# A change to a kernel

A Trainium2 kernel in Tile. Each change is traced through the code before it is run; then its result is given, and at the end why.

## The inputs

From the reference program:

~~~python
kernel_name = 'mk_gnn_resnorm_d4_gnn_r32_69cb88'
~~~

The reference program's inputs, by name, type and shape:

~~~text
x: float32 [3125, 128]
src: int32 [103125]
dst: int32 [103125]
edge_weight: float32 [103125]
L0_gnn_weight: float32 [128, 128]
L0_gnn_b: float32 [128]
L1_gnn_W: float32 [128, 128]
L1_gnn_att_src: float32 [4, 32]
L1_gnn_att_dst: float32 [4, 32]
L1_gnn_gat_bias: float32 [128]
L1_gnn_skip_W: float32 [128, 128]
L1_gnn_skip_b: float32 [128]
L1_gnn_ln_g: float32 [128]
L1_gnn_ln_b: float32 [128]
L2_gnn_Wq: float32 [128, 128]
L2_gnn_Wk: float32 [128, 128]
L2_gnn_Wv: float32 [128, 128]
L2_gnn_Wo: float32 [128, 128]
L3_gnn_w1_l: float32 [128, 256]
L3_gnn_w1_r: float32 [128, 256]
L3_gnn_b1: float32 [256]
L3_gnn_w2_l: float32 [256, 128]
L3_gnn_w2_r: float32 [256, 128]
L3_gnn_b2: float32 [128]
~~~

## The kernel

This version passes the check below. Parts that the changes do not touch are left out, as marked.

~~~python
from contextlib import ExitStack
import concourse.bass as bass
from concourse import mybir
from concourse.masks import make_identity
from concourse._compat import with_exitstack
F32 = mybir.dt.float32
BF16 = mybir.dt.bfloat16
I32 = mybir.dt.int32
AF = mybir.ActivationFunctionType
OP = mybir.AluOpType
AX = mybir.AxisListType
PSUM = bass.MemoryType.PSUM
P = 128
N = 3125
NB = 25
NP = NB * P
# ... lines 17 to 19 left out
G = 4
# ... lines 21 to 27 left out
EPS = 1e-5
# ... lines 29 to 32 left out
):
    nc = tc.nc
    cst = ctx.enter_context(tc.tile_pool(name="cst", bufs=1))
    dram = ctx.enter_context(tc.tile_pool(name="dram", bufs=1, space=bass.MemoryType.DRAM))
    table = dram.tile([NT, 2], F32, name="table")
    cd = dram.tile([NB, P, NP], F32, name="cd")
    ctd = dram.tile([NB, P, NP], F32, name="ctd")
    ident = cst.tile([P, P], F32, name="ident")
# ... lines 41 to 44 left out
    deg = cst.tile([P, NB], F32, name="deg")
# ... lines 46 to 53 left out
    def after_all(d, those):
        for e in those:
            info = mybir.DependencyInfo(mybir.DependencyClass.Sync, mybir.DependencyReason.DATA)
            tc.add_manual_dep(d.ins, e.ins.name, info, reason="additions to the table")
    with ExitStack() as st:
        ep = st.enter_context(tc.tile_pool(name="ep", bufs=1))
# ... lines 60 to 91 left out
        order = ep.tile([P, (2 * G - 1) * P], F32, name="order")
# ... lines 93 to 157 left out
    def copy(o, i):
        evac[0] ^= 1
        if evac[0]:
            nc.scalar.copy(o, i)
        else:
            nc.vector.tensor_copy(o, i)
    def transposed(ps, o, i):
        for b0, n in GB:
# ... lines 166 to 170 left out
        for b0, n in GB:
# ... lines 172 to 179 left out
        for b0, n in GB:
# ... lines 181 to 189 left out
    def layer_norm(o, i):
        with tc.tile_pool(name="ln", bufs=1) as lp:
            bs = lp.tile([P, NB, 6], F32, name="bs")
            mv = lp.tile([P, NB, 2], F32, name="mv")
# ... lines 194 to 197 left out
            sd = lp.tile([P, NB], F32, name="sd")
# ... lines 199 to 203 left out
    with ExitStack() as st:
        fp = st.enter_context(tc.tile_pool(name="fp0", bufs=1))
        cp = st.enter_context(tc.tile_pool(name="cp0", bufs=2))
# ... lines 207 to 213 left out
        for i in range(NB):
            cw = cp.tile([P, NP, 2], F32, name="cw")
# ... lines 216 to 226 left out
    with ExitStack() as st:
        lp = st.enter_context(tc.tile_pool(name="lp1", bufs=1))
        asr = lp.tile([P, H, NP], F32, name="asr")
        adc = lp.tile([P, NB, H], F32, name="adc")
        with tc.tile_pool(name="fp1", bufs=1) as fp, tc.tile_pool(name="ps1", bufs=4, space=PSUM) as ps:
# ... lines 232 to 248 left out
        cp = st.enter_context(tc.tile_pool(name="cp1", bufs=2))
        sp = st.enter_context(tc.tile_pool(name="sp1", bufs=3))
        ps = st.enter_context(tc.tile_pool(name="ps1b", bufs=4, space=PSUM))
        ap = st.enter_context(tc.tile_pool(name="ap1", bufs=2, space=PSUM))
        def counts(i):
            cc = cp.tile([P, NP], F32, name="cc")
            nc.sync.dma_start(cc, cd[i])
            own = cc[:, i * P : (i + 1) * P]
            nc.vector.tensor_tensor(own, own, ident, OP.add)
            no = cp.tile([P, NP], BF16, name="no")
            nc.gpsimd.tensor_scalar(no, cc, 0.0, -BIG, OP.is_equal, OP.mult)
            z = sp.tile([P, H], F32, name="z")
            return cc, no, z
# ... lines 262 to 317 left out
    scale = float(P) ** -0.5
    with ExitStack() as st:
        lp = st.enter_context(tc.tile_pool(name="lp2", bufs=1))
        qT = lp.tile([P, NP], F32, name="qT")
        kT = lp.tile([P, NP], F32, name="kT")
        with tc.tile_pool(name="fp2", bufs=1) as fp, tc.tile_pool(name="ps2", bufs=4, space=PSUM) as ps:
# ... lines 324 to 330 left out
        cp = st.enter_context(tc.tile_pool(name="cp2", bufs=2))
        sp = st.enter_context(tc.tile_pool(name="sp2", bufs=3))
# ... lines 333 to 335 left out
        for i in range(NB):
# ... lines 337 to 357 left out
            ct = cp.tile([P, NB, P], F32, name="ct")
            for b0, n in GB:
                tr = ps.tile([P, 512], F32, name="tr")
                for k in range(n):
                    nc.tensor.transpose(tr[:, k * P : (k + 1) * P], cc[:, (b0 + k) * P : (b0 + k + 1) * P], ident)
                copy(ct[:, b0 : b0 + n, :].rearrange("p b d -> p (b d)"), tr[:, : n * P])
            nc.sync.dma_start(ctd[:, :, i * P : (i + 1) * P].rearrange("b p d -> p b d"), ct)
            for b0, n in GB:
                tr = ps.tile([P, 512], F32, name="tr")
                for k in range(n):
                    nc.tensor.transpose(tr[:, k * P : (k + 1) * P], t[:, (b0 + k) * P : (b0 + k + 1) * P], ident)
                eT = sp.tile([P, 512], F32, name="eT")
                copy(eT[:, : n * P], tr[:, : n * P])
# ... lines 371 to 376 left out
    with ExitStack() as st:
        fp = st.enter_context(tc.tile_pool(name="fp3", bufs=1))
        cp = st.enter_context(tc.tile_pool(name="cp3", bufs=3))
# ... lines 380 to 382 left out
        nc.vector.tensor_scalar(rdeg, deg, 1.0, None, OP.max)
        nc.vector.reciprocal(rdeg, rdeg)
        rdr = fp.tile([P, NP], F32, name="rdr")
        for b0, n in GB:
            t = ps.tile([P, 512], F32, name="tr")
            for k in range(n):
                nc.tensor.transpose(t[:, k * P : (k + 1) * P], rdeg[:, b0 + k : b0 + k + 1].to_broadcast([P, P]), ident)
            copy(rdr[:, b0 * P : (b0 + n) * P], t[:, : n * P])
        def mean(o, i):
            acc = ap.tile([P, len(CH), 512], F32, name="acc")
            for b in range(NB):
                ct = cp.tile([P, NP], F32, name="ct")
                nc.sync.dma_start(ct, ctd[b])
                for k, (c, n) in enumerate(CH):
                    nc.tensor.matmul(acc[:, k, :n], i[:, b, :], ct[:, c : c + n], start=(b == 0), stop=(b == NB - 1))
            for k, (c, n) in enumerate(CH):
# ... lines 399 to 404 left out
        for f in range(2):
            for c, n in CH:
# ... lines 407 to 409 left out
                nc.scalar.activation(uT[:, f, c : c + n], t[:, :n], AF.Relu, bias=b1[:, f : f + 1])
        for b0, n in GB:
# ... lines 412 to 418 left out
            copy(nm[:, b0 : b0 + n, :].rearrange("p b d -> p (b d)"), t[:, : n * P])
        vT = fp.tile([P, NP], F32, name="vT")
        for c, n in CH:
# ... lines 422 to 424 left out
            copy(vT[:, c : c + n], t[:, :n])
        mean(aT, nm)
        nc.vector.tensor_tensor(aT, aT, vT, OP.add)
        nc.scalar.activation(aT, aT, AF.Sigmoid, bias=b2)
# ... lines 429 to 432 left out
ER = 816
EW = 256
WN = 5
NW = 640
NG = 5
BW = 16
# ... lines 439 to 444 stand in the diff
UP = 2.0**60
GM = 40.0
IG = [(0, 4), (4, 7), (11, 7), (18, 7)]
QG = [(0, 13), (13, 12)]
LN = N - (NB - 1) * P
GT = [(0, 4), (4, 4), (8, 4), (12, 4), (16, 4), (20, 2), (22, 2), (24, 1)]
# ... lines 451 to 455 left out
):
    nc = tc.nc
    cst = ctx.enter_context(tc.tile_pool(name="f_cst", bufs=1))
    dram = ctx.enter_context(tc.tile_pool(name="f_dram", bufs=1, space=bass.MemoryType.DRAM))
    td = dram.tile([P * ER // 16, 48], F32, name="td")
    ctd = dram.tile([NB, P, NP], BF16, name="f_ctd")
    wd = dram.tile([NP, NP], F32, name="wd")
    ident = cst.tile([P, P], F32, name="f_ident")
    make_identity(nc, ident)
    ident_b = cst.tile([P, P], BF16, name="ident_b")
    nc.vector.tensor_copy(ident_b, ident)
# ... lines 467 to 469 left out
    deg = cst.tile([P, NB], F32, name="f_deg")
    good = cst.tile([P, 4], F32, name="good")
    rr = [0]
    def copy(o, i):
        rr[0] ^= 1
        if rr[0]:
            nc.scalar.copy(o, i)
        else:
            nc.vector.tensor_copy(o, i)
    def load(name, ap, shape):
        t = cst.tile(shape, F32, name=name)
        with tc.issue_after(x_load.ins):
# ... lines 482 to 487 left out
    def split3(pool, o, i, shape, name, room=None):
        nc.scalar.copy(o(0), i)
        t = pool.tile(room or shape, F32, name=name + "1")[:, 0 : shape[1]]
        nc.vector.tensor_tensor(t, i, o(0), OP.subtract)
        nc.scalar.copy(o(1), t)
        u = pool.tile(room or shape, F32, name=name + "2")[:, 0 : shape[1]]
        nc.vector.tensor_tensor(u, t, o(1), OP.subtract)
        nc.scalar.copy(o(2), u)
    xw = cst.tile([P, NB, P], F32, name="f_xw")
    lp0 = ctx.enter_context(tc.tile_pool(name="f_lp0", bufs=2))
    zero = ctx.enter_context(ExitStack())
    zps = zero.enter_context(tc.tile_pool(name="f_zps", bufs=1, space=PSUM))
    front = ctx.enter_context(ExitStack())
    kp = front.enter_context(tc.tile_pool(name="kp", bufs=2))
    op_ = front.enter_context(tc.tile_pool(name="f_oh", bufs=2))
    of_ = front.enter_context(tc.tile_pool(name="f_of", bufs=6))
    ep = front.enter_context(tc.tile_pool(name="f_ep", bufs=1))
    cps = front.enter_context(tc.tile_pool(name="f_cps", bufs=3, space=PSUM))
    ramp = ep.tile([P, P], BF16, name="ramp")
    thr = ep.tile([P, NG], F32, name="thr")
    row_i = ep.tile([P, NG], I32, name="row_i")
    RR = ER // 16
    with ExitStack() as st:
        ea = st.enter_context(tc.tile_pool(name="f_ea", bufs=1))
        src_i = ea.tile([P, ER], I32, name="f_src_i")
        dst_i = ea.tile([P, ER], I32, name="f_dst_i")
# ... lines 514 to 516 left out
        for t, v, pad, eng in ((dst_i, dst, 8000, nc.sync), (src_i, src, 0, nc.scalar), (w_f, ew, 0, nc.sync)):
            nc.vector.memset(t[96:P, :], pad)
            body = v[0 : full * ER].rearrange("(p k) -> p k", k=ER)
            eng.dma_start(t[0:96, :], body[0:96, :])
            eng.dma_start(t[96:full, :], body[96:full, :])
            eng.dma_start(t[full : full + 1, 0:rest], v[full * ER : E].rearrange("(p k) -> p k", p=1))
        thr_i = ea.tile([P, NG], I32, name="thr_i")
        nc.gpsimd.iota(thr_i, pattern=[[P * KW, NG]], base=0, channel_multiplier=KW)
        thw_i = ea.tile([P, NW], I32, name="thw_i")
        nc.gpsimd.iota(thw_i, pattern=[[KW, NW]], base=0, channel_multiplier=0)
        base_i = ea.tile([P, 1], I32, name="base_i")
        nc.gpsimd.iota(base_i, pattern=[[0, 1]], base=0, channel_multiplier=RR)
        ramp_i = ea.tile([P, P], I32, name="f_ramp_i")
        nc.gpsimd.iota(ramp_i, pattern=[[1, P]], base=0, channel_multiplier=0)
        nc.vector.tensor_copy(thr, thr_i)
# ... lines 532 to 536 left out
        nc.vector.tensor_copy(diff[:, 0:1], ident[:, 0:1])
        nc.vector.tensor_tensor(diff[:, 1:], ident[:, 1:], ident[:, 0 : P - 1], OP.subtract)
        c_r = ea.tile([P, RR], I32, name="c_r")
        nc.vector.tensor_scalar(c_r, src_i.rearrange("p (a k) -> p a k", k=16)[:, :, 0], 7, None, OP.arith_shift_right)
        nc.vector.scalar_tensor_tensor(
            rk[:, 0:RR], dst_i.rearrange("p (a k) -> p a k", k=16)[:, :, 0], float(NB), c_r, OP.mult, OP.add
# ... lines 543 to 547 left out
        c_i = ea.tile([P, ER], I32, name="c_i")
        def rows(i):
            return i.rearrange("p (a k) -> p a k", k=16)
        dk = zps.tile([P, RR + 1], F32, name="dk", tag="acc0")
        nc.tensor.matmul(dk, diff, rk, start=True, stop=True)
        drk = ea.tile([P, RR + 1], F32, name="drk")
        nc.scalar.copy(drk, dk)
# ... lines 555 to 557 left out
        nc.vector.tensor_scalar(c_i, src_i, 7, None, OP.arith_shift_right)
        nc.vector.scalar_tensor_tensor(tab[:, :, 0, :], rows(dst_i), float(NB), rows(c_i), OP.mult, OP.add)
        nc.vector.scalar_tensor_tensor(tab[:, :, 1, :], rows(c_i), -float(P), rows(src_i), OP.mult, OP.add)
        nc.scalar.copy(tab[:, :, 2, :], rows(w_f))
        tdv = td.rearrange("(p a) k -> p (a k)", p=P)
        for h, eng in ((0, nc.sync), (64, nc.scalar)):
            eng.dma_start(tdv[h : h + 64, :], tab[h : h + 64].rearrange("p a t k -> p (a t k)"))
        less = ea.tile([P, NG, RR], F32, name="less")
        nc.vector.tensor_tensor(less, wr[:, :, 0:RR], thr[:, :, None].to_broadcast([P, NG, RR]), OP.is_lt)
        cnt = ea.tile([P, NG], F32, name="cnt")
        nc.vector.tensor_reduce(cnt, less, AX.X, OP.add)
        nc.vector.tensor_tensor(cnt, cnt, wr[:, :, RR], OP.add)
        nc.vector.tensor_scalar(cnt, cnt, 1.0, 0.0, OP.subtract, OP.max)
        nc.vector.tensor_scalar(row_i, cnt, float((P * ER - EW) // 16), None, OP.min)
        nc.vector.tensor_copy(ramp, ramp_i)
    egs = []
    for g in range(NG):
        eg = ep.tile([P, EW // 16, 3, 16], F32, name="eg", bufs=3)
        got = nc.gpsimd.indirect_dma_start(
            out=eg.rearrange("p a t k -> p (a t k)"), out_offset=None, in_=td,
            in_offset=bass.IndirectOffsetOnAxis(ap=row_i[:, g : g + 1], axis=0),
        )
        egs.append(eg)
        if g == 1:
            with tc.issue_after(got.ins):
                nc.gpsimd.memset(x[:, 0:1, 0:1], 0.0)
# ... lines 584 to 638 stand in the diff
    nc.gpsimd.memset(l0_br, 0.0)
    nc.scalar.dma_start(l0_br[0:1, :], l0_b.rearrange("(o k) -> o k", o=1))
    l1_wt = load("f_l1_wt", l1_w, [P, P])
    l1_swt = load("f_l1_swt", l1_sw, [P, P])
    gb_row = row("f_gb_row", l1_gb, P)
    sb_row = row("f_sb_row", l1_sb, P)
    g_row = row("f_g_row", l1_g, P)
# ... lines 646 to 648 left out
    for s, a in enumerate((l1_as, l1_ad)):
        for h in range(H):
            with tc.issue_after(x_load.ins):
# ... lines 652 to 655 left out
    wot = load("f_wo", l2_wo, [P, P])
    w1l = load("f_w1l", l3_w1l, [P, 2 * P])
    w1r = load("f_w1r", l3_w1r, [P, 2 * P])
    b1 = column("f_b1", l3_b1, 2 * P)
    w2l = load("f_w2l", l3_w2l.rearrange("(f p) d -> p f d", p=P), [P, 2, P])
    w2r = load("f_w2r", l3_w2r.rearrange("(f p) d -> p f d", p=P), [P, 2, P])
    b2 = row("f_b2", l3_b2, P)
# ... lines 663 to 668 stand in the diff
        for name, w in (("l1", l1_wt), ("q", wqt), ("k", wkt), ("v", wvt)):
            t = zps.tile([P, P], F32, name="trw", tag="acc3")
            nc.tensor.transpose(t, w, ident)
            tw[name] = ep.tile([P, P], F32, name="tw_" + name)
            nc.scalar.copy(tw[name], t)
        t = zps.tile([P, P], F32, name="trw", tag="acc3")
        nc.tensor.matmul(t[:, 0 : 2 * H], tw["l1"], att, start=True, stop=True)
        nc.scalar.copy(watt, t[:, 0 : 2 * H])
        t = zps.tile([P, P], F32, name="trw", tag="acc3")
        nc.tensor.matmul(t, tw["q"], tw["k"], start=True, stop=True)
        nc.scalar.copy(wyv[:, 0:P], t)
        t = zps.tile([P, P], F32, name="trw", tag="acc3")
        nc.tensor.matmul(t, tw["v"], wot, start=True, stop=True)
        nc.scalar.copy(wyv[:, P:], t)
    def xw_of(b0, n):
        t = zps.tile([P, 512], F32, name="trx", tag="acc0")
        for k in range(n):
            nc.tensor.transpose(t[:, k * P : (k + 1) * P], x[:, b0 + k, :], ident)
        xT = ep.tile([P, 512], F32, name="f_xTb", bufs=2)
        nc.scalar.copy(xT[:, : n * P], t[:, : n * P])
# ... lines 689 to 691 left out
        nc.scalar.copy(xw[:, b0 : b0 + n, :].rearrange("p b d -> p (b d)"), t[:, : n * P])
    def layer_norm(lp, o, i, blocks, scalar=False):
        b0, n = blocks
        bs = lp.tile([P, n, 6], F32, name="bs")
        mv = lp.tile([P, n, 2], F32, name="mv")
        for b in range(n):
            nc.vector.bn_stats(bs[:, b, :], i[:, b0 + b, :])
        for b in range(n):
            nc.vector.bn_aggr(mv[:, b, :], bs[:, b, :])
        sd = lp.tile([P, n], F32, name="sd")
        nc.vector.tensor_scalar(sd, mv[:, :, 1], EPS, None, OP.add)
        nc.scalar.activation(sd, sd, AF.Sqrt)
        nc.vector.reciprocal(sd, sd)
        if scalar:
            ms = lp.tile([P, n], F32, name="ms")
            nc.vector.scalar_tensor_tensor(ms, mv[:, :, 0], -1.0, sd, OP.mult, OP.mult)
            for b in range(n):
                nc.scalar.activation(
                    o[:, b0 + b, :], i[:, b0 + b, :], AF.Identity, bias=ms[:, b : b + 1], scale=sd[:, b : b + 1]
                )
            return
        for b in range(n):
            nc.vector.tensor_scalar(o[:, b0 + b, :], i[:, b0 + b, :], mv[:, b, 0:1], sd[:, b : b + 1], OP.subtract, OP.mult)
# ... lines 715 to 726 stand in the diff
            for j in range(h, h + m):
                todo.append(lambda j=j, a=cw[:, j - h, :]: nc.tensor.matmul(
                    accs[j // 4][:, j % 4, :], a, xw[:, i, :], start=False,
                    stop=(i == NB - 1 and (j % 4 == 3 or j == n - 1)), skip_group_check=True,
                ))
        return todo
# ... lines 733 to 755 stand in the diff
        def twos(k):
            k = k[:, b % 8, :, :, :].rearrange("p q w t -> p (q w) t")
            return k[:, :, None, :].to_broadcast([P, 2 * BW, P // 2, 2])
        def some(s):
            if b < NBT - 1:
                return [slice(0, 2 * BW if s < 2 else BW)]
            return [slice(0, LW)] + ([slice(BW, BW + LW)] if s < 2 else [])
        def packed(o, ww):
            return o[:, ww].rearrange("p w (a t) -> p w a t", t=2)
        for o, k in ((ohd, kd2), (ohc, kc2)):
            for ww in some(0):
                nc.vector.tensor_tensor(
                    packed(o, ww), twos(k)[:, ww],
                    ramp.rearrange("p (a t) -> p a t", t=2)[:, None, :, :].to_broadcast(
                        [P, ww.stop - ww.start, P // 2, 2]
                    ),
                    OP.is_equal,
                )
        wod = []
# ... lines 775 to 783 stand in the diff
                nc.scalar.activation(wod[2][:, BW + w, :], ohd[:, BW + w, :], AF.Copy, scale=w3[:, 1, at : at + 1])
# ... lines 785 to 803 stand in the diff
                nc.gpsimd.memset(cs[:, :, ((SB - 1) * BW + LW) * WN :], 0.0)
        ws = sp.tile([P, BW, P], F32, name="ws")
        for k in range(0, nw, 4):
            cp = cps.tile([P, 4, P], F32, name="cp", tag="cw")
            wp = cps.tile([P, 4, P], F32, name="wp", tag="cw")
            for j in range(4):
                for q in range(2):
                    w = q * BW + k + j
                    nc.tensor.matmul(
                        cp[:, j, 0:KW], ohd[:, w, :], ohc[:, w, 0:KW], start=(j == 0 and q == 0), stop=(j == 3 and q == 1),
                        skip_group_check=True,
                    )
            for j in range(4):
                for q in range(2):
                    w = q * BW + k + j
                    for s in range(3):
                        nc.tensor.matmul(
                            wp[:, j, :], ohc[:, w, :], wod[s][:, w, :], start=(j == 0 and q == 0 and s == 0),
                            stop=(j == 3 and q == 1 and s == 2), skip_group_check=True,
                        )
            i0 = (b % SB) * BW * WN + k * WN
            nc.scalar.copy(
                cs[:, :, i0 : i0 + 4 * WN].rearrange("p c (w i) -> p c w i", i=WN),
                cp[:, :, 0:KW].rearrange("p w (i c) -> p c w i", c=NB),
            )
# ... lines 829 to 851 stand in the diff
        if b == 2:
            products_of_weights()
# ... lines 854 to 869 stand in the diff
        t = ps.tile([P, 512], F32, name="tr", tag=tag)
        for k in range(n):
            nc.tensor.transpose(t[:, k * P : (k + 1) * P], x[:, b0 + k, :], ident)
        copy(xT[:, b0 * P : (b0 + n) * P], t[:, : n * P])
    lp = ctx.enter_context(tc.tile_pool(name="f_p12", bufs=1))
    xT = lp.tile([P, NP], F32, name="f_xT")
    self_ = lp.tile([P, NB, H, C + 1], F32, name="self_")
    vo = self_.rearrange("p b h c -> p b (h c)")
    nq = lp.tile([P, NB], F32, name="nq")
    nm = lp.tile([P, len(QG)], F32, name="f_nm")
# ... lines 880 to 885 left out
    def step():
        todo = [f for k, f in due if k <= now[0]]
        due[:] = [(k, f) for k, f in due if k > now[0]]
        for f in todo:
# ... lines 890 to 893 left out
    def highest(sp, v, n):
        t = bank()
        nc.tensor.transpose(t[0:n, 0:P], v, ident)
# ... lines 897 to 900 left out
        nc.vector.tensor_scalar(d, ident[:, 0:n], m[:, 0:1], None, OP.mult)
# ... lines 902 to 906 left out
    def norm1(sp, i, i0, n):
        bs = sp.tile([P, 13, 6], F32, name="bs1")[:, 0:n]
        mv = sp.tile([P, 13, 2], F32, name="mv1")[:, 0:n]
        for b in range(n):
            nc.vector.bn_stats(bs[:, b, :], i[:, i0 + b, :])
        for b in range(n):
            nc.vector.bn_aggr(mv[:, b, :], bs[:, b, :])
        sd = sp.tile([P, 13], F32, name="sd1")[:, 0:n]
        nc.vector.tensor_scalar(sd, mv[:, :, 1], EPS, None, OP.add)
        nc.scalar.activation(sd, sd, AF.Sqrt)
        return sp, mv, sd
    def norm2(state, o, i, i0, n):
        sp, mv, sd = state
        nc.vector.reciprocal(sd, sd)
        ms = sp.tile([P, 13], F32, name="ms1")[:, 0:n]
        nc.vector.scalar_tensor_tensor(ms, mv[:, :, 0], -1.0, sd, OP.mult, OP.mult)
        for b in range(n):
            nc.scalar.activation(
                o[:, i0 + b, :], i[:, i0 + b, :], AF.Identity, bias=ms[:, b : b + 1], scale=sd[:, b : b + 1]
            )
    def turn2(junk, b):
        t = bank()
        def one():
            nc.tensor.transpose(t[:, 0:P], x[:, b, :], ident)
            copy(xT[:, b * P : (b + 1) * P], t[:, 0:P])
# ... lines 932 to 936 left out
    def bound2(sp, q):
        i0, n = QG[q]
        mq = sp.tile([P, 1], F32, name="mq")
        nc.vector.tensor_reduce(mq, nq[:, i0 : i0 + n], AX.X, OP.max)
        d = highest(sp, mq, 1)
        def rest():
            mm = sp.tile([P, 1], F32, name="mm")
            spread(d, 1, mm)
            nc.scalar.activation(mm, mm, AF.Sqrt)
            nc.vector.tensor_scalar(nm[:, q : q + 1], mm, -1.0001, None, OP.mult)
        later(1, rest)
    def finish1(sp, g, gap):
        i0, n = IG[g]
        rs = r[:, i0 : i0 + n, :]
        xs = x[:, i0 : i0 + n, :]
# ... lines 952 to 980 left out
    with ExitStack() as st:
# ... lines 982 to 996 left out
        fp = st.enter_context(tc.tile_pool(name="f_fp1", bufs=2))
# ... lines 998 to 1003 left out
        for a, (b0, n) in zip(acc1, left):
# ... lines 1005 to 1086 left out
        cp = st.enter_context(tc.tile_pool(name="f_cp1", bufs=6))
        mp = st.enter_context(tc.tile_pool(name="f_mp1", bufs=8))
        dp = st.enter_context(tc.tile_pool(name="f_dp1", bufs=2))
        sp = st.enter_context(tc.tile_pool(name="f_sp1", bufs=2))
        for g, (b0, n) in enumerate(left):
# ... lines 1092 to 1113 left out
        def masks(g, hp, c):
            i0, n = IG[g]
# ... lines 1116 to 1122 left out
            ct = cp.tile([P, 7 * P], BF16, name="ct1")
            nc.sync.dma_start(ct[:, : n * P], ctd[c, :, i0 * P : (i0 + n) * P])
            ms = []
            for h in (hp, hp + 1):
                at = adrs[g, hp][:, h - hp, : n * P]
# ... lines 1128 to 1138 left out
        def products(acc, g, hp, c, k):
            ct, ms = ready_[g, hp, c]
            def out_(a, z):
                return acc[k][:, 0 : 2 * HW].rearrange("p (h s c) -> p h s c", s=3, c=PW)[:, :, :, a:z]
            nc.tensor.matmul(
                out_(F1, PW), ct[:, k * P : (k + 1) * P], vp[:, c, hp : hp + 2, :, 2 * F1 : V1],
                start=(c == 0), stop=False, skip_group_check=True,
            )
            for j in range(2):
                nc.tensor.matmul(
                    out_(0, 2 * F1)[:, j], ms[j][:, k * P : (k + 1) * P], vp[:, c, hp + j, :, 0 : 2 * F1],
                    start=False, stop=(c == NB - 1 and j == 1), skip_group_check=True,
# ... lines 1151 to 1157 left out
        def sums(acc, g, hp):
            i0, n = IG[g]
            pool = lp if (g, hp) == (len(IG) - 1, H - 2) else sp
# ... lines 1161 to 1167 left out
            fbb = [fb[:, s, i0 : i0 + n, hp : hp + 2, None].to_broadcast([P, n, 2, F1]) for s in range(2)]
# ... lines 1169 to 1171 left out
            nc.gpsimd.tensor_tensor(hi, hi, self_[:, i0 : i0 + n, hp : hp + 2, :], OP.add)
            if hp == 0:
                nc.gpsimd.tensor_copy(deg[:, i0 : i0 + n], nz[:, :, 0, 2 * F1])
            last = pool is lp
            def quotients():
                rz = pool.tile([P, 7, 2], F32, name="rz")[:, 0:n]
                nc.vector.tensor_scalar(rz, hi[:, :, :, C], 1e-38, None, OP.max)
                nc.vector.reciprocal(rz, rz)
# ... lines 1180 to 1182 left out
                rh = r[:, i0 : i0 + n, hp * C : (hp + 2) * C].rearrange("p b (h c) -> p b h c", c=C)
# ... lines 1184 to 1189 left out
        for x_, (g, hp, c) in enumerate(items):
            i0, n = IG[g]
            if (g, hp, c) == (1, 0, 0):
                zero.close()
# ... lines 1194 to 1201 left out
            if c == (2 if g else 0) and hp == (0 if g else H - 2):
                later(0, lambda: skips(i0, i0 + n))
# ... lines 1204 to 1213 left out
                    products(acc, g, hp, c, k)
            elif c == NB - 1:
                for k in range(n):
                    products(acc, g, hp, NB - 2, k)
                    products(acc, g, hp, NB - 1, k)
                sums(acc, g, hp)
# ... lines 1220 to 1226 stand in the diff
        o = p3.tile([P, n, 3, P], BF16, name=f"ip{g}")
        split3(lp, lambda s: o[:, :, s, :], i, [P, n, P], "is", [P, 4, P])
        return o
    scale = float(P) ** -0.5
    with ExitStack() as st:
        l2 = st.enter_context(tc.tile_pool(name="f_lp2", bufs=1))
        yT = l2.tile([P, NP], F32, name="yT")
        cp = st.enter_context(tc.tile_pool(name="f_cp2", bufs=3))
# ... lines 1235 to 1238 left out
        def turned_y(a, n):
            t = bank()
            nc.tensor.matmul(t[:, :n], wyv[:, 0:P], xT[:, a : a + n], start=True, stop=True)
            copy(yT[:, a : a + n], t[:, :n])
        def degrees():
            nc.vector.tensor_scalar(rdeg, deg, 1.0, None, OP.max)
            nc.vector.reciprocal(rdeg, rdeg)
            rd_ = dram.tile([NB, P], F32, name="rd_")
            t = bank()
            nc.tensor.transpose(t[0:NB, 0:P], rdeg, ident)
            rt = l2.tile([NB, P], F32, name="rt")
            nc.scalar.copy(rt, t[0:NB, 0:P])
# ... lines 1251 to 1255 left out
        def scores(q, c):
            i0, n = QG[q]
            w = min(n * P, N - i0 * P)
            ct = cp.tile([P, 13 * P], BF16, name="ct2")
            nc.sync.dma_start(ct[:, :w], ctd[c, :, i0 * P : i0 * P + w])
# ... lines 1261 to 1265 left out
            for a in range(0, w, m):
                s = ss.tile([P, 512], F32, name="s")
                nc.tensor.matmul(
                    s[:, :m], xT[:, c * P : (c + 1) * P], yT[:, i0 * P + a : i0 * P + a + m], start=True, stop=True
                )
                nc.scalar.activation(e[:, a : a + m], s[:, :m], AF.Exp, bias=nm[:, q : q + 1], scale=scale)
                nc.vector.tensor_tensor(e[:, a : a + m], e[:, a : a + m], ct[:, a : a + m], OP.mult)
            es[q, c] = e
        def products2(acc, q, c, k):
            nc.tensor.matmul(
                acc[k // 3][:, (k % 3) * (P + 1) : (k % 3 + 1) * (P + 1)], es[q, c][:, k * P : (k + 1) * P],
                vo[:, c, 0 : P + 1], start=(c == 0 and k % 3 == 0),
                stop=(c == NB - 1 and (k % 3 == 2 or k == QG[q][1] - 1)), skip_group_check=True,
            )
        def finish2(q):
            i0, n = QG[q]
            halves = [(i0, n // 2), (i0 + n // 2, n - n // 2)]
# ... lines 1283 to 1286 left out
            def two(h):
# ... lines 1288 to 1290 left out
                elif q == 0:
# ... lines 1292 to 1300 left out
        acc = None
        for x_, (q, c) in enumerate(items):
            i0, n = QG[q]
            if c == 0:
                acc = [ap.tile([P, 512], F32, name=f"acc2_{k}") for k in range((n + 2) // 3)]
            step()
# ... lines 1307 to 1313 stand in the diff
            if x_ + 1 < len(items):
                scores(*items[x_ + 1])
            if c < NB - 2:
                for k in range(n):
                    products2(acc, q, c, k)
            elif c == NB - 1:
# ... lines 1320 to 1324 left out
                for k0 in range(0, n, 3):
# ... lines 1326 to 1329 left out
                    nc.vector.reciprocal(z[:, 0:m], z[:, 0:m])
                    for j in range(m):
                        b = i0 + k0 + j
# ... lines 1333 to 1339 left out
    with ExitStack() as st:
        fp = st.enter_context(tc.tile_pool(name="f_fp3", bufs=1))
        cp = st.enter_context(tc.tile_pool(name="f_cp3", bufs=HB + 1))
        lp = st.enter_context(tc.tile_pool(name="f_lp3", bufs=2))
# ... lines 1344 to 1349 left out
        for g in range(3, len(GB)):
            b0, n = GB[g]
            ips[g] = in_parts(lp, g, x[:, b0 : b0 + n, :])
        def counts(b):
            ct = cp.tile([P, NP], BF16, name="ct3")
            nc.sync.dma_start(ct, ctd[b])
            return ct
        acc = [ap.tile([P, 512], F32, name=f"acc3_{k}") for k in range(len(CN))]
        def add1(ct, b, k):
            c, n = CN[k]
            for s in range(3):
                done = nc.tensor.matmul(
                    acc[k][:, :n], ips[b // 4][:, b % 4, s, :], ct[:, c : c + n], start=(b == 0 and s == 0),
                    stop=(b == NB - 1 and s == 2),
# ... lines 1364 to 1370 stand in the diff
                with tc.issue_after(done.ins):
                    turned(ps, xT, *GB[(b - 3) // 2])
            if b == 18:
                sd = fp.tile([P, 1], F32, name="f_sumdeg")
                nc.vector.tensor_reduce(sd, deg, AX.X, OP.add)
                t = ps.tile([P, 512], F32, name="tr")
                nc.tensor.matmul(t[:, 0:1], ones, sd, start=True, stop=True)
                nc.vector.tensor_scalar(good[:, 2:3], t[:, 0:1], float(E), None, OP.is_equal)
# ... lines 1379 to 1381 left out
        last = {b: counts(b) for b in range(NB - HB, NB)}
        ups = {}
        def hidden(k):
            c, n = CN[k]
            for f in range(2):
# ... lines 1387 to 1389 left out
                nc.scalar.activation(uT[:, f, c : c + n], t[:, :n], AF.Relu, bias=b1[:, f : f + 1])
# ... lines 1391 to 1399 left out
        def around(g):
            ups[g] = in_parts(lp, g, second(ap.tile([P, 512], F32, name=f"acc3_{g}"), g, w2l))
# ... lines 1402 to 1418 left out
        acc = [ap.tile([P, 4, P], F32, name=f"acc3_{g}") for g in range(len(GT) - 1)]
        acc.append(ps.tile([P, 4, P], F32, name="acc3_end", tag="tr"))
        def add2(ct, b, g):
            b0, n = GT[g]
            for j in range(n):
                for s in range(3):
                    nc.tensor.matmul(
                        acc[g][:, j, :], ct[:, (b0 + j) * P : (b0 + j + 1) * P], ups[b // 4][:, b % 4, s, :],
                        start=(b == 0 and s == 0 and j == 0), stop=(b == NB - 1 and s == 2 and j == n - 1),
                        skip_group_check=True,
                    )
        for b in range(NB - HB):
            ct = counts(b)
            for g in range(len(GT)):
                add2(ct, b, g)
        last = {b: counts(b) for b in range(NB - HB, NB)}
        mv = fp.tile([P, NB, 2], F32, name="mv3")
        sg = {}
        def sigmoid(g):
            b0, n = GT[g]
            t = lp.tile([P, 4, P], F32, name="t3")[:, 0:n]
            for j in range(n):
                nc.vector.scalar_tensor_tensor(
                    t[:, j, :], acc[g][:, j, :], rdeg[:, b0 + j : b0 + j + 1], v[:, b0 + j, :], OP.mult, OP.add
# ... lines 1443 to 1495 stand in the diff
    fl = ctx.enter_context(tc.tile_pool(name="fl", bufs=1))
    flag = fl.tile([1, 1], I32, name="flag")
    fast_path(tc, flag, *args)
    ok = nc.values_load(flag[0:1, 0:1], min_val=0, max_val=1, skip_runtime_bounds_check_because="a comparison's result")
    with tc.If(ok == 0):
        general_path(tc, *args)
# ... lines 1502 to 1507 left out
def kernel(**inputs):
# ... lines 1509 to 1518 left out
    for i, (shape, dtype) in enumerate(_OUTS):
# ... lines 1520 to 1525 left out
~~~

## The check

Each version is built for the chip and then run in the instruction-level simulator with its race detector on. The run must end, and the outputs must be finite and agree with the reference within bounds. A version can fail by a data race, a semaphore race, a deadlock, NaN or inf, wrong values, a read of memory that it has not written, or a refusal by the build. The simulator fills memory that was never written with NaN and refuses most reads of bytes that still belong to an earlier tile. Tile gives a tile its slot at its first write; tiles of one tag take their slots in the order in which the code first writes them, while other ready work may be reordered; a deadlock over slots is found when the kernel is built. The race detector takes semaphore waits and drains, with what follows from them, as order. Queue order serves between TensorE's matmuls and transposes, except in the row-tile case below; on another engine it does not order a compute instruction's write after an earlier compute instruction's read, whatever the distance. It also counts as data races, when nothing orders them, two engines on one PSUM bank and 32-partition quadrant, reads included; two matmuls from different row tiles of one tiling mode into one bank and quadrant; and two Pool instructions in which different Q7 cores both read or both write the same 16 partitions, the cores being counted from each operand's start partition. A wait on an engine's compute instruction covers its earlier compute instructions. Most reads of SBUF or PSUM bytes last written under another tensor's name are refused, padding included.

## Change 1, to the kernel above

~~~diff
--- before.py
+++ after.py
@@ -439,6 +439,9 @@
 KW = WN * NB
 NBT = NW // BW
 LW = 4
+NL = (NBT - 1) * BW + LW
+Z5 = 5
+ZB = 6
 Z0 = 20
 V1 = 100
 GA = 80.0
@@ -584,55 +587,60 @@
                 nc.gpsimd.memset(x[:, NF, :], 0.0)
     x_load = nc.sync.dma_start(x[:, 0:NF, :], x_in[0 : NF * P, :].rearrange("(b p) d -> p b d", p=P))
     nc.sync.dma_start(x[0:NR, NF, :], x_in[NF * P : N, :])
-    marked = []
-    def columns_of(g, behind=()):
-        with ExitStack() as q:
-            for i in behind:
-                q.enter_context(tc.issue_after(i.ins))
-            return columns_of_(egs[g], g)
-    def columns_of_(eg, g):
-        kic = ep.tile([P, EW], F32, name="kic", bufs=2)
-        nc.vector.tensor_scalar(
-            kic.rearrange("p (a k) -> p a k", k=16), eg[:, :, 0, :], thr[:, g : g + 1], None, OP.subtract
-        )
-        nc.vector.memset(kic[:, EW - 1 : EW], -1.0)
-        kid = ep.tile([P, EW], F32, name="kid", bufs=2)
-        nc.vector.tensor_copy(kid.rearrange("p (a k) -> p a k", k=16), eg[:, :, 1, :])
-        wei = ep.tile([P, EW], F32, name="wei", bufs=2)
-        nc.scalar.copy(wei.rearrange("p (a k) -> p a k", k=16), eg[:, :, 2, :])
-        return kid, kic, wei
-    def keys_of(kid, kic, wei):
+    def key_steps(g):
+        eg = egs[g]
+        kic = ep.tile([P, EW], F32, name="kic")
+        kid = ep.tile([P, EW], F32, name="kid")
+        wei = ep.tile([P, EW], F32, name="wei")
+        k_ = ep.tile([P, 4, P], BF16, name="k_")
+        w_ = ep.tile([P, 2, P], F32, name="w_")
         kd2 = kp.tile([P, P // BW, 2, BW, 2], BF16, name="kd2")
         kc2 = kp.tile([P, P // BW, 2, BW, 2], BF16, name="kc2")
         w2 = [kp.tile([P, P // BW, 2, BW, 2], BF16, name=f"w2_{s}") for s in range(3)]
-        k_ = ep.tile([P, 4, P], BF16, name="k_")
-        w_ = ep.tile([P, 2, P], F32, name="w_")
-        t = cps.tile([P, 4, P], F32, name="t", tag="cw")
-        for h in range(2):
-            nc.tensor.transpose(t[:, h, :], kid[:, h * P : (h + 1) * P], ident)
-            nc.tensor.transpose(t[:, 2 + h, :], kic[:, h * P : (h + 1) * P], ident)
-        nc.scalar.copy(k_, t)
-        t = cps.tile([P, 4, P], F32, name="t", tag="cw")
-        for h in range(2):
-            nc.tensor.transpose(t[:, h, :], wei[:, h * P : (h + 1) * P], ident)
-        nc.scalar.copy(w_, t[:, 0:2, :])
+        wt = ep.tile([P, 2, P], F32, name="wt")
+        wu = kp.tile([P, 2, P], F32, name="wu")
+        keys[g] = kd2, kc2, w2, wu
         def each(i, h):
             return i[:, h, :].rearrange("p (b w) -> p b w", w=BW)
         def pairs(i, h):
             return each(i, h)[:, :, :, None].to_broadcast([P, P // BW, BW, 2])
-        wt = ep.tile([P, 2, P], F32, name="wt", bufs=2)
-        wu = kp.tile([P, 2, P], F32, name="wu")
-        for h in range(2):
-            copy(kd2[:, :, h, :, :], pairs(k_, h))
-            copy(kc2[:, :, h, :, :], pairs(k_[:, 2:, :], h))
-            nc.scalar.copy(w2[0][:, :, h, :, :], pairs(w_, h))
-        for s, (i, o) in enumerate(((w_, wt), (wt, wu))):
+        def columns():
+            nc.vector.tensor_scalar(
+                kic.rearrange("p (a k) -> p a k", k=16), eg[:, :, 0, :], thr[:, g : g + 1], None, OP.subtract
+            )
+            nc.vector.memset(kic[:, EW - 1 : EW], -1.0)
+            nc.vector.tensor_copy(kid.rearrange("p (a k) -> p a k", k=16), eg[:, :, 1, :])
+            nc.scalar.copy(wei.rearrange("p (a k) -> p a k", k=16), eg[:, :, 2, :])
+        def turn():
+            t = cps.tile([P, 4, P], F32, name="t", tag="cw")
+            for h in range(2):
+                nc.tensor.transpose(t[:, h, :], kid[:, h * P : (h + 1) * P], ident)
+                nc.tensor.transpose(t[:, 2 + h, :], kic[:, h * P : (h + 1) * P], ident)
+            nc.scalar.copy(k_, t)
+            t = cps.tile([P, 4, P], F32, name="t", tag="cw")
+            for h in range(2):
+                nc.tensor.transpose(t[:, h, :], wei[:, h * P : (h + 1) * P], ident)
+            nc.scalar.copy(w_, t[:, 0:2, :])
+        def twice():
+            for h in range(2):
+                nc.scalar.copy(kd2[:, :, h, :, :], pairs(k_, h))
+                nc.vector.tensor_copy(kc2[:, :, h, :, :], pairs(k_[:, 2:, :], h))
+                nc.scalar.copy(w2[0][:, :, h, :, :], pairs(w_, h))
+        def less(s, i, o):
             for h in range(2):
                 nc.vector.tensor_tensor(each(o, h), each(i, h), w2[s][:, :, h, :, 0], OP.subtract)
-                ready_k = nc.scalar.copy(w2[s + 1][:, :, h, :, :], pairs(o, h))
-        marked[:] = [ready_k]
-        return kd2, kc2, w2, wu
-    keys = {0: keys_of(*columns_of(0))}
+        def part(s, o):
+            for h in range(2):
+                nc.scalar.copy(w2[s][:, :, h, :, :], pairs(o, h))
+        return [
+            columns, turn, twice, lambda: less(0, w_, wt), lambda: part(1, wt), lambda: less(1, wt, wu),
+            lambda: part(2, wu),
+        ]
+    keys = {}
+    for step_ in key_steps(0):
+        step_()
+    none = ep.tile([P, 10 * NB], F32, name="none")
+    nc.vector.memset(none, 0.0)
     l0_wt = cst.tile([P, P], F32, name="f_l0_wt")
     nc.scalar.dma_start(l0_wt, l0_w)
     l0_br = cst.tile([P, P], F32, name="l0_br")
@@ -663,6 +671,11 @@
     watt = cst.tile([P, 2 * H], F32, name="watt")
     wyv = cst.tile([P, 2 * P], F32, name="wyv")
     both = cst.tile([P, P], F32, name="f_both")
+    for i in range(NL * WN, NP, 10):
+        with tc.issue_after(x_load.ins):
+            nc.sync.dma_start(
+                wd[i : i + 10, :].rearrange("i k -> (i k)").rearrange("(p k) -> p k", p=P), none
+            )
     def products_of_weights():
         nc.gpsimd.tensor_tensor(both, gb_row, sb_row, OP.add)
         tw = {}
@@ -715,12 +728,12 @@
     def bias0(acc, n):
         for j in range(n):
             nc.tensor.matmul(acc[:, j, :], ones, l0_br, start=(j == 0), stop=False, skip_group_check=True)
-    def adds0(pool, i, accs, blocks):
+    def adds0(pool, i, accs, blocks, w=10):
         b0, n = blocks
         todo = []
-        for h in range(0, n, 10):
-            m = min(10, n - h)
-            cw = pool.tile([P, min(10, n), P], F32, name="cw")[:, 0:m]
+        for h in range(0, n, w):
+            m = min(w, n - h)
+            cw = pool.tile([P, min(w, n), P], F32, name="cw")[:, 0:m]
             nc.sync.dma_start(
                 cw.rearrange("p c d -> p (c d)"), wd[i * P : (i + 1) * P, (b0 + h) * P : (b0 + h + m) * P]
             )
@@ -733,23 +746,30 @@
     def add0(*args):
         for f in adds0(*args):
             f()
+    def adds5(k):
+        i, h = divmod(k, Z0 // Z5)
+        cw = zp.tile([P, Z5, P], F32, name="cw")
+        nc.sync.dma_start(
+            cw.rearrange("p c d -> p (c d)"), wd[i * P : (i + 1) * P, h * Z5 * P : (h + 1) * Z5 * P]
+        )
+        return [
+            lambda j=j: nc.tensor.matmul(
+                acc0[(h * Z5 + j) // 4][:, (h * Z5 + j) % 4, :], cw[:, j, :], xw[:, i, :], start=False,
+                stop=(i == NB - 1 and (h * Z5 + j) % 4 == 3), skip_group_check=True,
+            )
+            for j in range(Z5)
+        ]
     def end0(acc, b0, n):
         t = lp0.tile([P, 4, P], F32, name="r0")
         nc.vector.scalar_tensor_tensor(
             t[:, 0:n, :], acc[:, 0:n, :], 0.0, x[:, b0 : b0 + n, :], OP.max, OP.add
         )
         layer_norm(lp0, x[:, b0 : b0 + n, :], t, (0, n), True)
-    zp = front.enter_context(tc.tile_pool(name="f_zp", bufs=3))
+    zp = front.enter_context(tc.tile_pool(name="f_zp", bufs=ZB))
     sp = front.enter_context(tc.tile_pool(name="f_stg", bufs=2))
     SB = 2
     wv_ = wd.rearrange("(w i) (c d) -> w (i c) d", i=WN, d=P)
-    NL = (NBT - 1) * BW + LW
-    none = ep.tile([P, 10 * NB], F32, name="none")
     def make(b):
-        if b % 8 == 1 and b < NBT - 8:
-            keys[b // 8 + 1] = columns_of(b // 8 + 1, marked)
-        if b % 8 == 3 and b < NBT - 8:
-            keys[b // 8 + 1] = keys_of(*keys[b // 8 + 1])
         kd2, kc2, w2, w3 = keys[b // 8]
         ohd = op_.tile([P, 2 * BW, P], BF16, name="ohd")
         ohc = op_.tile([P, 2 * BW, P], BF16, name="ohc")
@@ -775,9 +795,8 @@
         for s in range(3):
             f = of_.tile([P, 2 * BW, P], BF16, name="wod")
             for ww in some(s):
-                made = nc.vector.tensor_tensor(packed(f, ww), packed(ohd, ww), twos(w2[s])[:, ww], OP.mult)
+                nc.vector.tensor_tensor(packed(f, ww), packed(ohd, ww), twos(w2[s])[:, ww], OP.mult)
             wod.append(f)
-        marked[1:] = [made]
         def more(k):
             for w in range(k, k + 4):
                 at = (b % 8) * BW + w
@@ -785,19 +804,30 @@
         return ohd, ohc, wod, more
     cs = None
     acc0 = None
-    done = 0
+    loads = 0
+    added = 0
     todo = []
-    soon = []
+    steps = []
     order = None
     cur = make(0)
     for k in range(0, BW, 4):
         cur[3](k)
     for b in range(NBT):
+        if b == 3:
+            order = ExitStack()
+            order.enter_context(
+                tc.manual_schedule(
+                    engines={mybir.EngineType.PE, mybir.EngineType.DVE, mybir.EngineType.Activation, mybir.EngineType.SP}
+                )
+            )
         ohd, ohc, wod, _ = cur
         cur = make(b + 1) if b + 1 < NBT else None
         nw = BW if b < NBT - 1 else LW
-        todo += soon
-        soon.clear()
+        if b % 8 == 0 and b < NBT - 8:
+            steps = key_steps(b // 8 + 1)
+        at = b % 8 if b < NBT - 8 else 7
+        if at in (0, 3, 5):
+            steps[{0: 0, 3: 3, 5: 5}[at]]()
         if b % SB == 0:
             cs = sp.tile([P, NB, SB * BW * WN], BF16, name="cs")
             if b + SB == NBT:
@@ -829,23 +859,15 @@
             if cur and (b + 1 < NBT - 1 or k < LW):
                 cur[3](k)
             nc.scalar.copy(ws[:, k : k + 4, :], wp)
-            m = 4 if k == 4 else 3
+            m = min(4 if k == 4 else 3, len(todo))
             for f in todo[:m]:
                 f()
             del todo[:m]
+            added += m
+            if k == 4 and at in (1, 2, 4, 6):
+                steps[{1: 1, 2: 2, 4: 4, 6: 6}[at]]()
         for a, e in ((0, 112), (112, KW)):
-            stored = nc.sync.dma_start(wv_[b * BW : b * BW + nw, a:e, :].rearrange("w k d -> k w d"), ws[a:e, 0:nw, :])
-        if b == 6:
-            nc.vector.memset(none, 0.0)
-            for i in range(NL * WN, NP, 10):
-                with tc.issue_after(stored.ins):
-                    nc.sync.dma_start(
-                        wd[i : i + 10, :].rearrange("i (p k) -> p i k", p=P), none.rearrange("p (i k) -> p i k", k=NB)
-                    )
-        if b % SB == SB - 1:
-            i0 = (b - SB + 1) * BW * WN
-            eng = nc.scalar if b == NBT - 1 else nc.sync
-            eng.dma_start(ctd[:, :, i0 : i0 + SB * BW * WN].rearrange("c d i -> d c i"), cs)
+            nc.sync.dma_start(wv_[b * BW : b * BW + nw, a:e, :].rearrange("w k d -> k w d"), ws[a:e, 0:nw, :])
         if b < 2:
             for blocks in GB[4 * b : 4 * b + 4]:
                 xw_of(*blocks)
@@ -854,16 +876,19 @@
             acc0 = [zps.tile([P, 4, P], F32, name=f"acc{k}", tag=f"acc{k}") for k in range(Z0 // 4)]
             for a in acc0:
                 bias0(a, 4)
-            order = ExitStack()
-            order.enter_context(tc.manual_schedule(engines={mybir.EngineType.PE}))
-        while acc0 and (done + 1) * P <= (b - 1) * BW * WN:
-            soon += adds0(zp, done, acc0, (0, Z0))
-            done += 1
-    for f in todo + soon:
+        while b > 2 and (loads // (Z0 // Z5) + 1) * P <= b * BW * WN and loads < added // Z5 + ZB:
+            todo += adds5(loads)
+            loads += 1
+        if b % SB == SB - 1:
+            i0 = (b - SB + 1) * BW * WN
+            nc.sync.dma_start(ctd[:, :, i0 : i0 + SB * BW * WN].rearrange("c d i -> d c i"), cs)
+    order.close()
+    for f in todo:
         f()
-    order.close()
-    for i in range(done, NB):
-        add0(zp, i, acc0, (0, Z0))
+    while loads < NB * Z0 // Z5:
+        for f in adds5(loads):
+            f()
+        loads += 1
     front.close()
     r = xw
     def turned(ps, xT, b0, n, tag="tr"):
@@ -1220,7 +1245,7 @@
     p3 = ctx.enter_context(tc.tile_pool(name="f_p3", bufs=1))
     rdeg = p3.tile([P, NB], F32, name="f_rdeg")
     rdr = p3.tile([P, NP], F32, name="f_rdr")
-    ct0 = p3.tile([P, NP], BF16, name="f_ct0")
+    ct0 = [p3.tile([P, NP], BF16, name=f"f_ct0_{b}") for b in range(2)]
     ips = {}
     def in_parts(lp, g, i):
         n = GB[g][1]
@@ -1307,7 +1332,8 @@
             if (q, c) == (0, 3):
                 degrees()
             if (q, c) == (1, 12):
-                nc.sync.dma_start(ct0, ctd[0])
+                for b in range(2):
+                    nc.sync.dma_start(ct0[b], ctd[b])
             if q == 0 and NB - 4 <= c < NB - 1:
                 a = split + (c - NB + 4) * 512
                 turned_y(a, min(512, N - a))
@@ -1364,7 +1390,7 @@
                 )
             return done
         for b in range(NB - HB):
-            ct = counts(b) if b else ct0
+            ct = counts(b) if b > 1 else ct0[b]
             for k in range(len(CN)):
                 done = add1(ct, b, k)
             if 3 <= b < 17 and b % 2:
@@ -1443,53 +1469,95 @@
                 )
             nc.scalar.activation(t, t, AF.Sigmoid)
             sg[g] = t
+        def total(g):
+            b0, n = GT[g]
+            nc.vector.tensor_tensor(r[:, b0 : b0 + n, :], sg[g], x[:, b0 : b0 + n, :], OP.add)
         def moments(g):
             b0, n = GT[g]
-            nc.vector.tensor_tensor(r[:, b0 : b0 + n, :], sg[g], x[:, b0 : b0 + n, :], OP.add)
             bs = lp.tile([P, 4, 6], F32, name="bs3")
+            return [
+                lambda j=j: nc.vector.bn_stats(bs[:, j, :], r[:, b0 + j, :]) for j in range(n)
+            ] + [lambda j=j: nc.vector.bn_aggr(mv[:, b0 + j, :], bs[:, j, :]) for j in range(n)]
+        def some(name, n, d=F32):
+            return lp.tile([P, 8], d, name=name)[:, 0:n]
+        def roots(b0, n):
+            va = some("var3", n)
+            half = some("half3", n, I32)
+            sd = some("sd3", n)
+            t = some("newton", n)
+            ms = some("ms3", n)
             for j in range(n):
-                nc.vector.bn_stats(bs[:, j, :], r[:, b0 + j, :])
-            for j in range(n):
-                nc.vector.bn_aggr(mv[:, b0 + j, :], bs[:, j, :])
-        def normal(b0, n, by_v=()):
-            va = lp.tile([P, 8], F32, name="var3")[:, 0:n]
-            nc.vector.tensor_scalar(va, mv[:, b0 : b0 + n, 1], EPS, None, OP.add)
-            half = lp.tile([P, 8], I32, name="half3")[:, 0:n]
-            nc.vector.tensor_scalar(half, va.bitcast(I32), 1, None, OP.arith_shift_right)
-            sd = lp.tile([P, 8], F32, name="sd3")[:, 0:n]
-            nc.vector.tensor_scalar(sd.bitcast(I32), half, -1.0, float(0x5F3759DF), OP.mult, OP.add)
-            t = lp.tile([P, 8], F32, name="newton")[:, 0:n]
-            for _ in range(3):
-                nc.vector.tensor_tensor(t, sd, sd, OP.mult)
-                nc.vector.scalar_tensor_tensor(t, t, -0.5, va, OP.mult, OP.mult)
-                nc.vector.scalar_tensor_tensor(sd, t, 1.5, sd, OP.add, OP.mult)
-            ms = lp.tile([P, 8], F32, name="ms3")[:, 0:n]
-            nc.vector.scalar_tensor_tensor(ms, mv[:, b0 : b0 + n, 0], -1.0, sd, OP.mult, OP.mult)
-            for j in range(n):
-                b = b0 + j
-                if b in by_v:
-                    nc.vector.tensor_scalar(x[:, b, :], r[:, b, :], sd[:, j : j + 1], ms[:, j : j + 1], OP.mult, OP.add)
+                by[b0 + j] = sd[:, j : j + 1], ms[:, j : j + 1]
+            return [
+                lambda: nc.vector.tensor_scalar(va, mv[:, b0 : b0 + n, 1], EPS, None, OP.add),
+                lambda: nc.vector.tensor_scalar(half, va.bitcast(I32), 1, None, OP.arith_shift_right),
+                lambda: nc.vector.tensor_scalar(sd.bitcast(I32), half, -1.0, float(0x5F3759DF), OP.mult, OP.add),
+            ] + [
+                lambda: nc.vector.tensor_tensor(t, sd, sd, OP.mult),
+                lambda: nc.vector.scalar_tensor_tensor(t, t, -0.5, va, OP.mult, OP.mult),
+                lambda: nc.vector.scalar_tensor_tensor(sd, t, 1.5, sd, OP.add, OP.mult),
+            ] * 3 + [
+                lambda: nc.vector.scalar_tensor_tensor(ms, mv[:, b0 : b0 + n, 0], -1.0, sd, OP.mult, OP.mult),
+            ]
+        def scaled(b0, n, on_v=False):
+            for b in range(b0, b0 + n):
+                sd, ms = by[b]
+                if on_v:
+                    nc.vector.tensor_scalar(x[:, b, :], r[:, b, :], sd, ms, OP.mult, OP.add)
                 else:
-                    nc.scalar.activation(
-                        x[:, b, :], r[:, b, :], AF.Identity, bias=ms[:, j : j + 1], scale=sd[:, j : j + 1]
-                    )
+                    nc.scalar.activation(x[:, b, :], r[:, b, :], AF.Identity, bias=ms, scale=sd)
+        def store(b0, n):
             m = min(n, NF - b0)
-            nc.sync.dma_start(out[b0 * P : (b0 + m) * P, :].rearrange("(b p) d -> p b d", p=P), x[:, b0 : b0 + m, :])
             if m < n:
                 nc.sync.dma_start(out[NF * P : N, :], x[0:NR, NF, :])
+            nc.sync.dma_start(out[b0 * P : (b0 + m) * P, :].rearrange("(b p) d -> p b d", p=P), x[:, b0 : b0 + m, :])
+        def mixed(*lists):
+            for k in range(max(len(l) for l in lists)):
+                for l in lists:
+                    if k < len(l):
+                        l[k]()
+        by = {}
+        chain = []
         with tc.manual_schedule(engines={mybir.EngineType.DVE, mybir.EngineType.Activation}):
             for g in range(len(GT)):
                 for b in range(NB - HB, NB):
                     add2(last[b], b, g)
                 sigmoid(g)
                 if g == 2:
-                    normal(0, 8)
+                    chain = roots(0, 8)
+                elif g == 3:
+                    scaled(0, 4)
                 elif g == 4:
-                    normal(8, 8)
+                    chain = roots(8, 8)
+                    scaled(4, 4)
+                    store(0, 8)
                 elif g == 5:
-                    normal(16, 4)
-                moments(g)
-            normal(20, 5, (NB - 2, NB - 1))
+                    scaled(8, 4)
+                elif g == 6:
+                    chain = roots(16, 4)
+                    scaled(12, 2)
+                mixed(chain[:4])
+                total(g)
+                mixed(moments(g), chain[4:])
+                chain = []
+            n = 5
+            va = some("var3", n)
+            sd = some("sd3", n)
+            nc.scalar.activation(some("root3", 1), deg[:, 0:1], AF.Sqrt)
+            scaled(14, 2)
+            store(8, 8)
+            nc.vector.tensor_scalar(va, mv[:, 20:25, 1], EPS, None, OP.add)
+            nc.scalar.activation(sd, va, AF.Sqrt)
+            scaled(16, 4, True)
+            store(16, 4)
+            nc.vector.reciprocal(sd, sd)
+            ms = some("ms3", n)
+            nc.vector.scalar_tensor_tensor(ms, mv[:, 20:25, 0], -1.0, sd, OP.mult, OP.mult)
+            for j in range(n):
+                by[20 + j] = sd[:, j : j + 1], ms[:, j : j + 1]
+            scaled(20, 3)
+            scaled(23, 2, True)
+            store(20, 5)
 @with_exitstack
 def gnn_kernel(ctx, tc, *args):
     nc = tc.nc
~~~

### Trace

1. The hunks, in the diff's order.
   - Constants: `NL` becomes a module constant, `Z5 = 5`, `ZB = 6`.
   - Key building: `columns_of`/`keys_of` become `key_steps(g)`, seven closures. `kic`, `kid`, `wei`, `wt` lose `bufs=2` and take the pool's one slot. `none` is written earlier.
   - The zero stores to `wd` rows from `NL * WN` move before the loop, with a flat view.
   - `adds0` gets `w`; `adds5` loads 5-block pieces into `zp`, which now has 6 slots.
   - The main loop opens `manual_schedule` at b == 3 for PE, DVE, Activation and SP, runs the steps, and issues loads by a count. The `ctd` stores all go to `nc.sync`.
   - `ct0` becomes two tiles.
   - The tail: `normal` splits into `roots`, `scaled` and `store`, `total` is taken out of `moments`, and `mixed` is new; the last five blocks use a ScalarE Sqrt.

2. Constants. `NBT` = 640 / 16 = 40 and `NL` = 39·16 + 4 = 628, so `NL * WN` = 3140. The zero loop takes i = 3140 to 3190, six trips. Each covers 10·3200 = 32000 floats, and `none` is 128·250 = 32000, so the shapes agree. The last product store (b = 39, nw = 4) covers rows 3120 to 3139, leaving neither gap nor overlap. `none` has its memset directly after its tile call, before the stores.

3. Is each key set complete before `make` reads it? `steps = key_steps(b // 8 + 1)` runs at b = 0, 8, 16, 24, giving g = 1 to 4; g = 0 runs whole before the loop. For g = 1, `columns` is at b = 0, `turn` at b = 1 (k == 4), `twice` at 2, `less(0)` at 3, `part(1)` at 4, `less(1)` at 5, `part(2)` at 6. `make(8)` is called at b = 7 and is the first reader of `keys[1]`. From b = 32, `at` is 7 and no step runs again. All of `kd2`, `kc2`, `w2[0..2]`, `wu` are written by then.

4. Can the single slots cycle? `kic`/`kid`/`wei` of g + 1 are first written at b = 8g, while those of g were last read in `turn` at b = 8g − 7. `wt` is written in `less(0)` at 8g + 3, and its previous reader was `less(1)` at 8g − 3. `kp` has two slots: generation 2's `kd2` is written at b = 10, and generation 0's last readers are `make(7)` and its `more`, both at b = 6. Every release comes earlier in program order.

5. `eg` has three slots for five gathers. Gather 3 needs `columns` of 0, issued before the loop; gather 4 needs `columns` of 1, at b = 0. Neither waits for later Pool work, so the Pool queue makes no cycle. `columns` of 3 and 4 come at b = 16 and 24.

6. Does fixed order on four engines deadlock on `cw` in `zp`? The load loop demands `loads < added // Z5 + ZB`. Load L reuses the slot of L − 6; permission means `added // 5` > L − 6, so all five matmuls of load L − 6 have already been issued. Example: L = 6 needs `added` ≥ 5, which finishes load 0. `m` is now capped by `len(todo)`, so `added` counts real calls only. Each SP load therefore waits on earlier PE work alone. After `order.close()` the whole `todo` drains before further loads, and each later load runs its matmuls at once.

7. Are the `wd` rows written before a load reads them? At b = 3 the bound is `(loads // 4 + 1) * 128 <= 240`, true for loads 0 to 3 and false at load 4. Blocks 0 to 2 have stored rows 0 to 239. At b = 20 the bound 1600 allows i up to 11, needing 1536 rows. At b = 39 the bound 3120 allows i ≤ 23; loads 96 to 99 follow the loop and include the zero rows. `wd` is one DRAM tile, so stores and loads are tracked and waited on. The SP queue alone would not order them: the Trainium skill's DMA page says a dependent DMA needs the first one's completion semaphore. Tracking supplies that.

8. Indices in `adds5`: h runs 0 to 3, so `h * 5 + j` spans 0 to 19, over five `acc0` banks of four. `start=False` relies on `bias0`, whose start precedes at b == 2; columns have their bits set by it. Stop falls on j' % 4 == 3 at i = 24, once per bank. `cw` pieces take 2560 bytes × 6 = 15360, exactly the former 5120 × 3. PSUM remains five `acc` banks plus three `cps` banks.

9. The extra `t` tiles of `turn` share tag `cw` in `cps`, three slots. They are written after the `cp` and `wp` of k == 4 have their Activation copies issued. PE waits on earlier Activation work only. The `ohd`/`ohc` pair and six `wod` slots hold two `make` generations; `make(b + 1)` replaces b − 1, whose matmuls are already issued.

10. `cs`: two slots, Pool memset on the last pair, copies, then one SP store after the loads. The store depends on copies issued before it. The padding beyond `LW` still has its memset.

11. `ct0`: both tiles are loaded at (1, 12) under their own names; b = 0 and 1 read `ct0[b]`, b ≥ 2 calls `counts(b)`. `p3` grows by 6400 bytes per partition across later stages. The total cannot be formed from printed lines, so this stays a residual risk.

12. Tail arithmetic. `roots(0, 8)` at g == 2 follows moments of groups 0 and 1 (blocks 0–7); `roots(8, 8)` at g == 4 follows groups 2 and 3; `roots(16, 4)` at g == 6 follows group 4. The chain has 3 + 9 + 1 = 13 items; four run before `total`, nine after, in order. `by` is filled at creation, but `scaled(0, 4)` comes at g == 3, after the chain ended. Group g's `total` reads x before `scaled` overwrites those blocks.

13. Slots of `sd3`/`ms3`, two each in `f_lp3`. Generation 2 is written at g == 6, after generation 0's last reader `scaled(4, 4)` at g == 4. Generation 3's `sd` is written by the Sqrt, after `scaled(14, 2)`, the last reader of generation 1. Generation 2 is read by `scaled(16, 4, True)` and kept meanwhile. Does the fixed DVE/Activation order form a cycle? Each wait points backwards.

14. Last five blocks: eps is added, then Sqrt, reciprocal, `ms` = −mean·sd, and r·sd + ms: the same normalisation. `root3` is written from `deg` and never read. The stores cover 0–7, 8–15, 16–19 and 20–24, the last split by `m < n` for the partial block. Operands are SBUF fp32 with [P, 1] scalars, legal for both engines.

15. Weighing. No certain fault was found. The riskiest new access is the `cw` load into six slots under fixed SP/PE order, closed by `loads < added // Z5 + ZB`. The `wd` reads are closed by the row bound and tile tracking. Left over are the unprinted space total and the builder's handling of the four-engine order. The forecast is a pass.

Verdict before the run: it passes the check (chance of passing: 82 in 100).

### Result

The version passed the check.

## Why change 1 passed

A near version read memory that it had not written, or went out of bounds:

~~~text
RuntimeError: Attempt to read data for sbuf tensor w2_1_569 (id: 103) accessed memory that's uninitialized
~~~

From that version to this one:

~~~diff
--- before.py
+++ after.py
@@ -824,9 +824,9 @@
         cur = make(b + 1) if b + 1 < NBT else None
         nw = BW if b < NBT - 1 else LW
-        if b % 8 == 1 and b < NBT - 8:
+        if b % 8 == 0 and b < NBT - 8:
             steps = key_steps(b // 8 + 1)
-        at = b % 8 if b < NBT - 8 else 0
-        if at in (1, 4, 5):
-            steps[{1: 0, 4: 3, 5: 5}[at]]()
+        at = b % 8 if b < NBT - 8 else 7
+        if at in (0, 3, 5):
+            steps[{0: 0, 3: 3, 5: 5}[at]]()
         if b % SB == 0:
             cs = sp.tile([P, NB, SB * BW * WN], BF16, name="cs")
@@ -865,6 +865,6 @@
             del todo[:m]
             added += m
-            if (at, k) in ((2, 4), (3, 4), (5, 4), (6, 4)):
-                steps[{2: 1, 3: 2, 5: 4, 6: 6}[at]]()
+            if k == 4 and at in (1, 2, 4, 6):
+                steps[{1: 1, 2: 2, 4: 4, 6: 6}[at]]()
         for a, e in ((0, 112), (112, KW)):
             nc.sync.dma_start(wv_[b * BW : b * BW + nw, a:e, :].rearrange("w k d -> k w d"), ws[a:e, 0:nw, :])
~~~

The easiest place to break is the order of the seven closures of `key_steps`, now spread over loop trips. `less(1, wt, wu)` subtracts `w2[1][:, :, h, :, 0]`, and only `part(1, wt)` writes that tile.

In the near version `steps[5]`, which is `less(1, wt, wu)`, ran at the top of the trip with `at` 5. `steps[4]`, which is `part(1, wt)`, ran in the same trip but later, at `k == 4`. The read stood before the write in program order, so dependency tracking had no earlier write to wait for. The message names `w2_1_569`. The generation is likely g = 1: `key_steps(0)` runs in list order before the loop and fills one of the two `kp` slots, and the second was still unwritten.

The passing version runs `steps[4]` at `at` 4 through `if k == 4 and at in (1, 2, 4, 6)` and `steps[5]` at `at` 5. The whole order is then 0 to 6 over trips 0 to 6, and `make(8)` at b = 7 finds all six key tiles written. The deciding rule, that a tile must be written before it is read in program order, comes from the code and the message.

The other risk, `cw` slots under the fixed order, is closed by `loads < added // Z5 + ZB`.

The trace in hindsight. The forecast was right. Step 3 decided it: it lists `part(1)` at 4 and `less(1)` at 5, the order that matters. It asked only whether `make` finds the keys complete, though, and never tested that `less(1)` reads `w2[1]`.

Step 6 is false in "waits on earlier PE work alone": a load also waits for the stores to `wd`, as step 7 says. Step 9 is false in "PE waits on earlier Activation work only": the transposes in `turn` read `kid` and `kic`, written by `nc.vector`. Neither changes the result, since those writers are also earlier.

Step 11 left the space total open and step 15 the four-engine order; the pass settles that the build accepts both. It settles nothing about the chip (not run).

To carry over. When a helper is cut into closures run on separate loop trips, write down the trip and the place within the trip of each closure, and check that every tile one closure reads was written by an earlier one, not only that all are finished before the final consumer.
